# CIN tower kernel: tidying of the staged weight views and of the GpSimd helper for the layer-0 remainder rows

A Trainium2 kernel in raw Bass, reviewed for correctness before it was run.

## The reference

~~~python
import numpy as np
import jax
import jax.numpy as jnp
def _softmax(x, axis=-1):
    return jax.nn.softmax(x, axis=axis)
def _gelu(x):
    return jax.nn.gelu(x, approximate=True)
def _silu(x):
    return jax.nn.silu(x)
def _sigmoid(x):
    return jax.nn.sigmoid(x)
def _layernorm(x, axis=-1, eps=1e-05):
    m = jnp.mean(x, axis=axis, keepdims=True)
    v = jnp.var(x, axis=axis, keepdims=True)
    return (x - m) / jnp.sqrt(v + eps)
def _scatter_add(tgt, idx, src, axis=0):
    return tgt.at[idx].add(src)
def _segment_sum(src, seg, n):
    return jax.ops.segment_sum(src, seg, n)
kernel_name = 'mk_dlrm_tower_d1_rec_r8_a4b44a'
def setup_inputs(seed: int=0):
    np.random.seed(seed)
    _w = jnp.asarray
    def _rec_inputs():
        import jax
        import jax.numpy as jnp
        _tk = jax.random.key(seed)
        dense_ctx = jax.random.normal(jax.random.fold_in(_tk, 190), (512, 16), jnp.float32)
        ids = jnp.stack([jax.random.randint(jax.random.fold_in(_tk, 200 + f), (512,), 0, v, jnp.int32) for f, v in enumerate([1000, 12500, 1250, 12500, 12500, 1000, 1250, 1000, 125000, 125000, 12500, 12500, 125000, 1250, 1250, 12500, 125000, 1250, 12500, 12500, 1250, 1250, 1000, 1000, 1250, 12500, 1000, 1250, 125000, 1000, 1000, 12500])], axis=1)
        tbl_0 = 0.05 * jax.random.normal(jax.random.fold_in(_tk, 500 + 0), (1000, 16), jnp.float32)
        tbl_1 = 0.05 * jax.random.normal(jax.random.fold_in(_tk, 500 + 1), (12500, 16), jnp.float32)
        tbl_2 = 0.05 * jax.random.normal(jax.random.fold_in(_tk, 500 + 2), (1250, 16), jnp.float32)
        tbl_3 = 0.05 * jax.random.normal(jax.random.fold_in(_tk, 500 + 3), (12500, 16), jnp.float32)
        tbl_4 = 0.05 * jax.random.normal(jax.random.fold_in(_tk, 500 + 4), (12500, 16), jnp.float32)
        tbl_5 = 0.05 * jax.random.normal(jax.random.fold_in(_tk, 500 + 5), (1000, 16), jnp.float32)
        tbl_6 = 0.05 * jax.random.normal(jax.random.fold_in(_tk, 500 + 6), (1250, 16), jnp.float32)
        tbl_7 = 0.05 * jax.random.normal(jax.random.fold_in(_tk, 500 + 7), (1000, 16), jnp.float32)
        tbl_8 = 0.05 * jax.random.normal(jax.random.fold_in(_tk, 500 + 8), (125000, 16), jnp.float32)
        tbl_9 = 0.05 * jax.random.normal(jax.random.fold_in(_tk, 500 + 9), (125000, 16), jnp.float32)
        tbl_10 = 0.05 * jax.random.normal(jax.random.fold_in(_tk, 500 + 10), (12500, 16), jnp.float32)
        tbl_11 = 0.05 * jax.random.normal(jax.random.fold_in(_tk, 500 + 11), (12500, 16), jnp.float32)
        tbl_12 = 0.05 * jax.random.normal(jax.random.fold_in(_tk, 500 + 12), (125000, 16), jnp.float32)
        tbl_13 = 0.05 * jax.random.normal(jax.random.fold_in(_tk, 500 + 13), (1250, 16), jnp.float32)
        tbl_14 = 0.05 * jax.random.normal(jax.random.fold_in(_tk, 500 + 14), (1250, 16), jnp.float32)
        tbl_15 = 0.05 * jax.random.normal(jax.random.fold_in(_tk, 500 + 15), (12500, 16), jnp.float32)
        tbl_16 = 0.05 * jax.random.normal(jax.random.fold_in(_tk, 500 + 16), (125000, 16), jnp.float32)
        tbl_17 = 0.05 * jax.random.normal(jax.random.fold_in(_tk, 500 + 17), (1250, 16), jnp.float32)
        tbl_18 = 0.05 * jax.random.normal(jax.random.fold_in(_tk, 500 + 18), (12500, 16), jnp.float32)
        tbl_19 = 0.05 * jax.random.normal(jax.random.fold_in(_tk, 500 + 19), (12500, 16), jnp.float32)
        tbl_20 = 0.05 * jax.random.normal(jax.random.fold_in(_tk, 500 + 20), (1250, 16), jnp.float32)
        tbl_21 = 0.05 * jax.random.normal(jax.random.fold_in(_tk, 500 + 21), (1250, 16), jnp.float32)
        tbl_22 = 0.05 * jax.random.normal(jax.random.fold_in(_tk, 500 + 22), (1000, 16), jnp.float32)
        tbl_23 = 0.05 * jax.random.normal(jax.random.fold_in(_tk, 500 + 23), (1000, 16), jnp.float32)
        tbl_24 = 0.05 * jax.random.normal(jax.random.fold_in(_tk, 500 + 24), (1250, 16), jnp.float32)
        tbl_25 = 0.05 * jax.random.normal(jax.random.fold_in(_tk, 500 + 25), (12500, 16), jnp.float32)
        tbl_26 = 0.05 * jax.random.normal(jax.random.fold_in(_tk, 500 + 26), (1000, 16), jnp.float32)
        tbl_27 = 0.05 * jax.random.normal(jax.random.fold_in(_tk, 500 + 27), (1250, 16), jnp.float32)
        tbl_28 = 0.05 * jax.random.normal(jax.random.fold_in(_tk, 500 + 28), (125000, 16), jnp.float32)
        tbl_29 = 0.05 * jax.random.normal(jax.random.fold_in(_tk, 500 + 29), (1000, 16), jnp.float32)
        tbl_30 = 0.05 * jax.random.normal(jax.random.fold_in(_tk, 500 + 30), (1000, 16), jnp.float32)
        tbl_31 = 0.05 * jax.random.normal(jax.random.fold_in(_tk, 500 + 31), (12500, 16), jnp.float32)
        _rk = jax.random.fold_in(_tk, 7)
        W_top1 = 0.0606339 * jax.random.normal(jax.random.fold_in(_tk, 801), (272, 512), jnp.float32)
        W_top2 = 0.0441942 * jax.random.normal(jax.random.fold_in(_tk, 802), (512, 256), jnp.float32)
        W_top3 = 0.0625 * jax.random.normal(jax.random.fold_in(_tk, 803), (256, 1), jnp.float32)
        b_top1 = jnp.zeros((512,), jnp.float32)
        b_top2 = jnp.zeros((256,), jnp.float32)
        return (dense_ctx, ids, tbl_0, tbl_1, tbl_2, tbl_3, tbl_4, tbl_5, tbl_6, tbl_7, tbl_8, tbl_9, tbl_10, tbl_11, tbl_12, tbl_13, tbl_14, tbl_15, tbl_16, tbl_17, tbl_18, tbl_19, tbl_20, tbl_21, tbl_22, tbl_23, tbl_24, tbl_25, tbl_26, tbl_27, tbl_28, tbl_29, tbl_30, tbl_31, W_top1, b_top1, W_top2, b_top2, W_top3)
    dense_ctx, ids, tbl_0, tbl_1, tbl_2, tbl_3, tbl_4, tbl_5, tbl_6, tbl_7, tbl_8, tbl_9, tbl_10, tbl_11, tbl_12, tbl_13, tbl_14, tbl_15, tbl_16, tbl_17, tbl_18, tbl_19, tbl_20, tbl_21, tbl_22, tbl_23, tbl_24, tbl_25, tbl_26, tbl_27, tbl_28, tbl_29, tbl_30, tbl_31, W_top1, b_top1, W_top2, b_top2, W_top3 = _rec_inputs()
    def _L0_rec_setup():
        import jax, jax.numpy as jnp
        import numpy as np
        NUM_FIELDS = 32
        EMBED_DIM = 16
        BATCH = 512
        CROSS_SIZES = [128, 128, 128]
        def _cin_forward(x, Ws, bs):
            x0 = x
            h = x
            xs = []
            n_layers = len(Ws)
            for i in range(n_layers):
                B, F, E = x0.shape
                G = h.shape[1]
                z = (x0[:, :, None, :] * h[:, None, :, :]).reshape(B, F * G, E)
                y = jax.nn.relu(jnp.einsum('oc,bce->boe', Ws[i], z) + bs[i][None, :, None])
                if i != n_layers - 1:
                    half = y.shape[1] // 2
                    x_keep, h = (y[:, :half, :], y[:, half:, :])
                else:
                    x_keep, h = (y, y)
                xs.append(x_keep)
            return jnp.sum(jnp.concatenate(xs, axis=1), axis=2)
        key = jax.random.key(seed)
        ks = jax.random.split(key, 8)
        x = jax.random.normal(ks[0], (BATCH, NUM_FIELDS, EMBED_DIM), dtype=jnp.float32)
        prev = NUM_FIELDS
        inp = {'x': x}
        for i, cs in enumerate(CROSS_SIZES):
            in_ch = NUM_FIELDS * prev
            scale = 1.0 / np.sqrt(in_ch)
            inp[f'W{i}'] = jax.random.uniform(ks[1 + 2 * i], (cs, in_ch), dtype=jnp.float32, minval=-scale, maxval=scale)
            inp[f'b{i}'] = jax.random.uniform(ks[2 + 2 * i], (cs,), dtype=jnp.float32, minval=-scale, maxval=scale)
            prev = cs // 2
        return inp
    _L0_rec_all = _L0_rec_setup()
    _L0_rec_in = {k: v for k, v in _L0_rec_all.items() if k in ('W0', 'b0', 'W1', 'b1', 'W2', 'b2')}
    del _L0_rec_all
    return {'dense_ctx': dense_ctx, 'ids': ids, 'tbl_0': tbl_0, 'tbl_1': tbl_1, 'tbl_2': tbl_2, 'tbl_3': tbl_3, 'tbl_4': tbl_4, 'tbl_5': tbl_5, 'tbl_6': tbl_6, 'tbl_7': tbl_7, 'tbl_8': tbl_8, 'tbl_9': tbl_9, 'tbl_10': tbl_10, 'tbl_11': tbl_11, 'tbl_12': tbl_12, 'tbl_13': tbl_13, 'tbl_14': tbl_14, 'tbl_15': tbl_15, 'tbl_16': tbl_16, 'tbl_17': tbl_17, 'tbl_18': tbl_18, 'tbl_19': tbl_19, 'tbl_20': tbl_20, 'tbl_21': tbl_21, 'tbl_22': tbl_22, 'tbl_23': tbl_23, 'tbl_24': tbl_24, 'tbl_25': tbl_25, 'tbl_26': tbl_26, 'tbl_27': tbl_27, 'tbl_28': tbl_28, 'tbl_29': tbl_29, 'tbl_30': tbl_30, 'tbl_31': tbl_31, 'W_top1': W_top1, 'b_top1': b_top1, 'W_top2': W_top2, 'b_top2': b_top2, 'W_top3': W_top3, 'L0_rec_W0': _L0_rec_in['W0'], 'L0_rec_b0': _L0_rec_in['b0'], 'L0_rec_W1': _L0_rec_in['W1'], 'L0_rec_b1': _L0_rec_in['b1'], 'L0_rec_W2': _L0_rec_in['W2'], 'L0_rec_b2': _L0_rec_in['b2']}
def reference(dense_ctx, ids, tbl_0, tbl_1, tbl_2, tbl_3, tbl_4, tbl_5, tbl_6, tbl_7, tbl_8, tbl_9, tbl_10, tbl_11, tbl_12, tbl_13, tbl_14, tbl_15, tbl_16, tbl_17, tbl_18, tbl_19, tbl_20, tbl_21, tbl_22, tbl_23, tbl_24, tbl_25, tbl_26, tbl_27, tbl_28, tbl_29, tbl_30, tbl_31, W_top1, b_top1, W_top2, b_top2, W_top3, L0_rec_W0, L0_rec_b0, L0_rec_W1, L0_rec_b1, L0_rec_W2, L0_rec_b2):
    import jax
    import jax.numpy as jnp
    def _L0_rec_ref(x, W0, b0, W1, b1, W2, b2):
        import jax, jax.numpy as jnp
        import numpy as np
        NUM_FIELDS = 32
        EMBED_DIM = 16
        BATCH = 512
        CROSS_SIZES = [128, 128, 128]
        def _cin_forward(x, Ws, bs):
            x0 = x
            h = x
            xs = []
            n_layers = len(Ws)
            for i in range(n_layers):
                B, F, E = x0.shape
                G = h.shape[1]
                z = (x0[:, :, None, :] * h[:, None, :, :]).reshape(B, F * G, E)
                y = jax.nn.relu(jnp.einsum('oc,bce->boe', Ws[i], z) + bs[i][None, :, None])
                if i != n_layers - 1:
                    half = y.shape[1] // 2
                    x_keep, h = (y[:, :half, :], y[:, half:, :])
                else:
                    x_keep, h = (y, y)
                xs.append(x_keep)
            return jnp.sum(jnp.concatenate(xs, axis=1), axis=2)
        return _cin_forward(x, [W0, W1, W2], [b0, b1, b2])
    e = jnp.stack([tbl_0[ids[:, 0]], tbl_1[ids[:, 1]], tbl_2[ids[:, 2]], tbl_3[ids[:, 3]], tbl_4[ids[:, 4]], tbl_5[ids[:, 5]], tbl_6[ids[:, 6]], tbl_7[ids[:, 7]], tbl_8[ids[:, 8]], tbl_9[ids[:, 9]], tbl_10[ids[:, 10]], tbl_11[ids[:, 11]], tbl_12[ids[:, 12]], tbl_13[ids[:, 13]], tbl_14[ids[:, 14]], tbl_15[ids[:, 15]], tbl_16[ids[:, 16]], tbl_17[ids[:, 17]], tbl_18[ids[:, 18]], tbl_19[ids[:, 19]], tbl_20[ids[:, 20]], tbl_21[ids[:, 21]], tbl_22[ids[:, 22]], tbl_23[ids[:, 23]], tbl_24[ids[:, 24]], tbl_25[ids[:, 25]], tbl_26[ids[:, 26]], tbl_27[ids[:, 27]], tbl_28[ids[:, 28]], tbl_29[ids[:, 29]], tbl_30[ids[:, 30]], tbl_31[ids[:, 31]]], axis=1)
    z = _L0_rec_ref(e, L0_rec_W0, L0_rec_b0, L0_rec_W1, L0_rec_b1, L0_rec_W2, L0_rec_b2)
    z = z.reshape(z.shape[0], -1)
    h = jnp.concatenate([z, dense_ctx], axis=1)
    h = jnp.maximum(h @ W_top1 + b_top1, 0.0)
    h = jnp.maximum(h @ W_top2 + b_top2, 0.0)
    y = h @ W_top3
    return y
_drawn_inputs = setup_inputs
def setup_inputs(seed=0):
    import zlib
    import numpy as np
    out = dict(_drawn_inputs(seed))
    spreads = {'b_top1': (0.0, 0.357), 'b_top2': (0.0, 0.408)}
    factors = {'tbl_0': 8.0,
     'tbl_1': 8.0,
     'tbl_2': 8.0,
     'tbl_3': 8.0,
     'tbl_4': 8.0,
     'tbl_5': 8.0,
     'tbl_6': 8.0,
     'tbl_7': 8.0,
     'tbl_8': 8.0,
     'tbl_9': 8.0,
     'tbl_10': 8.0,
     'tbl_11': 8.0,
     'tbl_12': 8.0,
     'tbl_13': 8.0,
     'tbl_14': 8.0,
     'tbl_15': 8.0,
     'tbl_16': 8.0,
     'tbl_17': 8.0,
     'tbl_18': 8.0,
     'tbl_19': 8.0,
     'tbl_20': 8.0,
     'tbl_21': 8.0,
     'tbl_22': 8.0,
     'tbl_23': 8.0,
     'tbl_24': 8.0,
     'tbl_25': 8.0,
     'tbl_26': 8.0,
     'tbl_27': 8.0,
     'tbl_28': 8.0,
     'tbl_29': 8.0,
     'tbl_30': 8.0,
     'tbl_31': 8.0,
     'L0_rec_W0': 8.0,
     'L0_rec_W1': 8.0,
     'L0_rec_W2': 8.0,
     'L0_rec_b0': 4.919,
     'L0_rec_b1': 6.997,
     'L0_rec_b2': 7.302}
    for name, (base, spread) in spreads.items():
        noise = np.random.default_rng([zlib.crc32(name.encode()), seed]).standard_normal(out[name].shape)
        drawn = base * np.exp(spread * noise) if base else spread * noise
        out[name] = jnp.asarray(drawn.astype(out[name].dtype))
    for name, factor in factors.items():
        out[name] = (out[name] * factor).astype(out[name].dtype)
    return out
~~~

## The kernel before

This version passed the check below.

~~~python
from contextlib import ExitStack
import concourse.bass as bass
from concourse import mybir
F32 = mybir.dt.float32
F32R = mybir.dt.float32r
I32 = mybir.dt.int32
ALU = mybir.AluOpType
ACT = mybir.ActivationFunctionType
AX_X = mybir.AxisListType.X
P = 128
FIELDS = 32
EMB = 16
HALF = 64
COLS = 512
SAMPLES = COLS // EMB
QUARTER = P // FIELDS
LOOKUPS = SAMPLES // QUARTER
PAIR_TILES = FIELDS // 2 // QUARTER
ROWS = FIELDS + FIELDS // 2
REST = 3 * FIELDS
CROSS_TILES = FIELDS * HALF // P
UNIT = 2
UNITS = CROSS_TILES // UNIT
UNITS0 = PAIR_TILES // UNIT
SPLIT = {1: "pool", 2: "pool", 4: "dve", 5: "pool", 6: "dve"}
SPLITS = len(SPLIT)
PLAINS = UNITS - SPLITS
PLAIN_RING = 4
SPLIT_RING = 5
LAG = 2
LOW_LAG = 3
XREP_PARTS = 2
TOP_DMAS = 5
EARLY_TOPS = 3
GATHERS_BEFORE_REST = 4
CHUNK_SPLITS = 2 * SPLITS
CHUNK_PLAINS = 2 * PLAINS + UNITS0
assert 2 * CHUNK_SPLITS % SPLIT_RING == 0 and 2 * CHUNK_PLAINS % PLAIN_RING == 0
def fixed(c, value):
    return isinstance(c, int) and c == value
def cin_tower(nc, ids, table, w0a, w0b, w0_rest, w1, w2, biases, dense,
              top1, top1_bias, top2, top2_bias, top3, out):
    chunks = ids.shape[1] // LOOKUPS - 1
    batch = chunks * SAMPLES
    hidden1 = top1.shape[1]
    hidden2 = top2.shape[2]
    tiles1 = hidden1 // P
    tiles2 = hidden2 // P
    assert chunks % 2 == 0 and chunks >= 6 and batch <= COLS
    assert tiles1 == EARLY_TOPS + 1 and tiles2 <= 2
    x0_dram = nc.dram_tensor("x0_rows", (chunks, ROWS, COLS), F32, kind="Internal").ap()
    with ExitStack() as ctx:
        def sb(name, shape, dt=F32):
            return ctx.enter_context(nc.sbuf_tensor(name, shape, dt))
        def bank(name):
            return ctx.enter_context(nc.psum_tensor(name, [P, COLS], F32))
        def sem(name):
            return ctx.enter_context(nc.semaphore(name))
        idx_local = sb("idx_local", [P, (chunks + 1) * LOOKUPS], I32)
        idx_offset = idx_local[:, chunks * LOOKUPS:(chunks + 1) * LOOKUPS]
        idx = sb("idx", [P, 2, LOOKUPS], I32)
        gathered = sb("gathered", [P, 2, LOOKUPS * EMB])
        rot = sb("rot", [P, PAIR_TILES + 1, COLS])
        rest_rot = sb("rest_rot", [FIELDS, 2, COLS])
        xrep = sb("xrep", [P, 2, CROSS_TILES, COLS])
        z_plain = sb("z_plain", [P, PLAIN_RING, UNIT, COLS])
        z_whole = sb("z_whole", [P, SPLIT_RING, UNIT, COLS])
        z_high = sb("z_high", [P, SPLIT_RING, UNIT, COLS], F32R)
        z_low = sb("z_low", [P, SPLIT_RING, UNIT, COLS], F32R)
        rest_whole = sb("rest_whole", [FIELDS, COLS])
        rest_parts = sb("rest_parts", [REST, COLS], F32R)
        kept01 = sb("kept01", [P, 2, COLS])
        kept2 = sb("kept2", [P, COLS])
        w0_sb = sb("w0_sb", [P, PAIR_TILES, P])
        w0b_sb = sb("w0b_sb", [P, PAIR_TILES, P])
        w_plain = [None] + [sb(f"w{i}_plain", [P, PLAINS, UNIT, P]) for i in (1, 2)]
        w_low = [None] + [sb(f"w{i}_low", [P, SPLITS, UNIT, P], F32R) for i in (1, 2)]
        w_high = [None] + [sb(f"w{i}_high", [P, SPLITS, UNIT, P], F32R) for i in (1, 2)]
        w_rest = sb("w_rest", [REST, P])
        w_rest_parts = sb("w_rest_parts", [REST, P], F32R)
        bias_sb = sb("bias_sb", [P, 3])
        sums01 = sb("sums01", [P, batch])
        sums2 = sb("sums2", [P, batch])
        top1_bias_sb = sb("top1_bias_sb", [P, tiles1])
        top2_bias_sb = sb("top2_bias_sb", [P, tiles2])
        top3_sb = sb("top3_sb", [P, tiles2])
        out_sb = sb("out_sb", [1, batch])
        dense_sb = sb("dense_sb", [EMB, batch])
        top1d_sb = sb("top1d_sb", [EMB, hidden1])
        staging = z_whole[:].rearrange("p r u n -> p (r u n)")[:, 0:2 * SPLITS * UNIT * P]
        w_whole = [None] + [staging.rearrange("p (l j t n) -> p l j t n", l=2, j=SPLITS, t=UNIT)[:, i] for i in (0, 1)]
        spare = xrep[:, 0, :, :].rearrange("p j n -> p (j n)")
        top1_sb = spare[:, 0:2 * hidden1].rearrange("p (t n) -> p t n", t=2)
        top2_sb = spare[:, 2 * hidden1:2 * hidden1 + tiles1 * hidden2].rearrange("p (t n) -> p t n", t=tiles1)
        hid1 = z_plain[:].rearrange("p r u n -> p (r u) n")[:, 0:tiles1, 0:batch]
        hid2 = z_plain[:].rearrange("p r u n -> p (r u) n")[:, tiles1:tiles1 + tiles2, 0:batch]
        y = [bank("y0"), bank("y1"), bank("y2")]
        h = [bank("h0"), bank("h1")]
        mlp = [bank(f"mlp{i}") for i in range(EARLY_TOPS)] + [h[0]]
        ids_loaded = sem("ids_loaded")
        w0_loaded = sem("w0_loaded")
        w_loaded = [None, sem("w1_loaded"), sem("w2_loaded")]
        bias_loaded = sem("bias_loaded")
        dense_loaded = sem("dense_loaded")
        top_loaded = sem("top_loaded")
        idx_ready = sem("idx_ready")
        pool_steps = sem("pool_steps")
        rows_gathered = [sem("rows_gathered_a"), sem("rows_gathered_b")]
        x0_stored = [sem("x0_stored_a"), sem("x0_stored_b")]
        rest_loaded = sem("rest_loaded")
        rot_loaded = [sem(f"rot_loaded{k}") for k in range(UNITS0)]
        xrep_loaded = [[sem(f"xrep_loaded_{'ab'[u]}{q}") for q in range(XREP_PARTS)] for u in range(2)]
        w0_folded = sem("w0_folded")
        w_high_ready = sem("w_high_ready")
        w_low_ready = sem("w_low_ready")
        plain_made = sem("plain_made")
        plain_used = sem("plain_used")
        whole_made = sem("whole_made")
        high_made = sem("high_made")
        low_made = {"dve": sem("low_made_dve"), "pool": sem("low_made_pool")}
        split_used = sem("split_used")
        rest_made = sem("rest_made")
        rest_high = sem("rest_high")
        rest_low = sem("rest_low")
        rest_used = sem("rest_used")
        h_ready = [sem("h0_ready"), sem("h1_ready")]
        kept_ready = [sem("kept0_ready"), sem("kept1_ready"), sem("kept2_ready")]
        kept01_summed = sem("kept01_summed")
        kept2_summed = sem("kept2_summed")
        hid1_acc = sem("hid1_acc")
        hid1_ready = sem("hid1_ready")
        hid2_acc = sem("hid2_acc")
        hid2_ready = sem("hid2_ready")
        score_acc = sem("score_acc")
        score_ready = sem("score_ready")
        out_stored = sem("out_stored")
        def plain0(c, k):
            return k if fixed(c, 0) else UNITS0 + CHUNK_PLAINS * (c - 1) + PLAINS + k
        def plains_before(k):
            return sum(1 for j in range(k) if j not in SPLIT)
        def plain_number(layer, c, k):
            before = plains_before(k)
            if layer == 2:
                before += PLAINS + (0 if fixed(c, chunks - 1) else UNITS0)
            return UNITS0 + CHUNK_PLAINS * c + before
        def split_number(layer, c, k):
            before = sum(1 for j in range(k) if j in SPLIT) + (SPLITS if layer == 2 else 0)
            return CHUNK_SPLITS * c + before
        def low_number(layer, c, k):
            same = [j for j in sorted(SPLIT) if SPLIT[j] == SPLIT[k]]
            return 2 * len(same) * c + (len(same) if layer == 2 else 0) + same.index(k)
        def plain_slot(layer, u, c, k):
            at = k if layer == 0 and fixed(c, 0) else (
                plain0(u, k) if layer == 0 and u else
                plain0(2, k) if layer == 0 else plain_number(layer, c if fixed(c, chunks - 1) else u, k))
            return at % PLAIN_RING
        def split_slot(layer, u, k):
            return split_number(layer, u, k) % SPLIT_RING
        def over_chunks(eng, pair):
            pair(0, 1, True, False)
            with eng.Fori(1, chunks // 2 - 1) as i:
                pair(2 * i, i + 1, False, False)
            pair(chunks - 2, chunks // 2, False, True)
        block = ctx.enter_context(nc.Block())
        @block.sync
        def _(sp):
            sp.dma_start(idx_local[:], ids).then_inc(ids_loaded, 16)
            sp.dma_start(w0_sb[:], w0a).then_inc(w0_loaded, 16)
            sp.dma_start(w0b_sb[:], w0b).then_inc(w0_loaded, 16)
            for part in range(3):
                sp.dma_start(w_rest[FIELDS * part:FIELDS * (part + 1), :], w0_rest).then_inc(w0_loaded, 16)
            sp.dma_start(bias_sb[:], biases).then_inc(bias_loaded, 16)
            for layer, w in ((1, w1), (2, w2)):
                sp.dma_start(w_whole[layer], w[:, PLAINS:UNITS]).then_inc(w_loaded[layer], 16)
                sp.dma_start(w_plain[layer][:], w[:, 0:PLAINS]).then_inc(w_loaded[layer], 16)
            sp.dma_start(dense_sb[:], dense).then_inc(dense_loaded, 16)
            sp.dma_start(top1d_sb[:], top1[2 * P:2 * P + EMB, :]).then_inc(dense_loaded, 16)
            def store_x0(c, u, n):
                sp.wait_ge(rows_gathered[u], 16 * LOOKUPS * n)
                rows = x0_dram[c].rearrange("f (s n) -> (f s) n", s=QUARTER)
                sp.dma_start(rows[0:P, :], gathered[:, u, :]).then_inc(x0_stored[u], 16)
                sp.dma_start(rows[P:ROWS * QUARTER, :], gathered[0:P // 2, u, :]).then_inc(x0_stored[u], 16)
            def load_rot(c, u, n, start):
                sp.wait_ge(x0_stored[u], 32 * n)
                if not start:
                    sp.wait_ge(rest_made, c)
                    sp.wait_ge(plain_made, plain0(c - 1, UNITS0))
                at = x0_dram[c]
                def window(first_row, *dims):
                    return bass.AP(tensor=at.tensor, offset=at[first_row:first_row + 1, :].offset,
                                   ap=[[COLS * step, count] for step, count in dims] + [[1, COLS]])
                sp.dma_start(rest_rot[:], window(0, (1, FIELDS), (FIELDS // 2, 2))).then_inc(rest_loaded, 16)
                sp.dma_start(rot[:, 0, :], window(0, (1, FIELDS), (0, QUARTER))).then_inc(rot_loaded[0], 16)
                for k in range(UNITS0):
                    sp.dma_start(rot[:, 1 + UNIT * k:1 + UNIT * (k + 1), :],
                                 window(UNIT * k, (1, FIELDS), (PAIR_TILES, QUARTER), (1, UNIT))
                                 ).then_inc(rot_loaded[k], 16)
            def load_xrep(c, u, n, first):
                if not first:
                    sp.wait_ge(plain_made, plain_number(2, c - 2, UNITS))
                    sp.wait_ge(whole_made, split_number(2, c - 2, UNITS))
                per = CROSS_TILES // XREP_PARTS
                for q in range(XREP_PARTS):
                    for half in range(2):
                        win = x0_dram[c][2 * per * q + half:2 * per * q + half + 1, :]
                        src = bass.AP(tensor=win.tensor, offset=win.offset,
                                      ap=[[0, HALF], [2 * COLS, per], [1, COLS]])
                        sp.dma_start(xrep[HALF * half:HALF * (half + 1), u, per * q:per * (q + 1), :],
                                     src).then_inc(xrep_loaded[u][q], 16)
            def pair(c, n, first, last):
                for u in range(2):
                    store_x0(c + u, u, n)
                    load_rot(c + u, u, n, first and u == 0)
                    load_xrep(c + u, u, n, first)
            over_chunks(sp, pair)
            sp.dma_start(top1_bias_sb[:], top1_bias).then_inc(top_loaded, 16)
            sp.dma_start(top2_bias_sb[:], top2_bias).then_inc(top_loaded, 16)
            sp.dma_start(top3_sb[:], top3).then_inc(top_loaded, 16)
            sp.wait_ge(plain_made, plain_number(2, chunks - 2, UNITS))
            sp.wait_ge(whole_made, split_number(2, chunks - 2, UNITS))
            sp.dma_start(top1_sb, top1[0:2 * P, :].rearrange("(t p) n -> p t n", t=2)).then_inc(top_loaded, 16)
            sp.dma_start(top2_sb, top2).then_inc(top_loaded, 16)
            sp.wait_ge(score_ready, 1)
            sp.dma_start(out, out_sb[:]).then_inc(out_stored, 16)
            sp.wait_ge(out_stored, 16)
        def make_rest_low(eng, ns, c):
            eng.wait_ge(rest_high, 3 * c + 1)
            ns.tensor_tensor(out=rest_parts[0:FIELDS, :], in0=rest_whole[:],
                             in1=rest_parts[0:FIELDS, :].bitcast(F32),
                             op=ALU.subtract).then_inc(rest_low, 1)
        def make_low(eng, ns, who, layer, c, u, k):
            slot = split_slot(layer, u, k)
            eng.wait_ge(high_made, split_number(layer, c, k) + 1)
            ns.tensor_tensor(out=z_low[:, slot, :, :], in0=z_whole[:, slot, :, :],
                             in1=z_high[:, slot, :, :].bitcast(F32),
                             op=ALU.subtract).then_inc(low_made[who], 1)
        @block.gpsimd
        def _(pool):
            def begin_gathers(c, u, n):
                if not fixed(n, 0):
                    pool.wait_ge(x0_stored[u], 32 * n)
                    pool.sem_inc(pool_steps, 1)
                pool.wait_ge(ids_loaded, 16)
                nc.gpsimd.tensor_tensor(out=idx[:, u, :],
                                        in0=idx_local[:, bass.ds(c * LOOKUPS, LOOKUPS)],
                                        in1=idx_offset, op=ALU.add).then_inc(idx_ready, 1)
                pool.wait_ge(idx_ready, c + 1)
                pool.sem_inc(pool_steps, 1)
            def gather(u, q):
                nc.gpsimd.indirect_dma_start(
                    out=gathered[:, u, q * EMB:(q + 1) * EMB], out_offset=None, in_=table,
                    in_offset=bass.IndirectOffsetOnAxis(ap=idx[:, u, q:q + 1], axis=0),
                ).then_inc(rows_gathered[u], 16)
            def pair(c0, n, first, last):
                for u in range(2):
                    c = c0 + u
                    if not last:
                        begin_gathers(c + 2, u, n)
                    for k in sorted(SPLIT):
                        if SPLIT[k] == "pool":
                            make_low(pool, nc.gpsimd, "pool", 1, c, u, k)
                    if not last:
                        for q in range(GATHERS_BEFORE_REST):
                            gather(u, q)
                    if not (last and u == 1):
                        make_rest_low(pool, nc.gpsimd, c + 1)
                    if not last:
                        for q in range(GATHERS_BEFORE_REST, LOOKUPS):
                            gather(u, q)
                    for k in sorted(SPLIT):
                        if SPLIT[k] == "pool":
                            make_low(pool, nc.gpsimd, "pool", 2, c, u, k)
            for u in range(2):
                begin_gathers(u, u, 0)
                for q in range(LOOKUPS):
                    gather(u, q)
            make_rest_low(pool, nc.gpsimd, 0)
            over_chunks(pool, pair)
        @block.vector
        def _(dve):
            dve.wait_ge(w0_loaded, 16 * 5)
            nc.vector.tensor_tensor(out=w0_sb[:], in0=w0_sb[:], in1=w0b_sb[:], op=ALU.add).then_inc(w0_folded, 1)
            dve.wait_ge(w_high_ready, 1)
            nc.vector.tensor_tensor(out=w_rest_parts[2 * FIELDS:REST, :], in0=w_rest[2 * FIELDS:REST, :],
                                    in1=w_rest_parts[2 * FIELDS:REST, :].bitcast(F32),
                                    op=ALU.subtract).then_inc(w_low_ready, 1)
            for layer in (1, 2):
                for j, k in enumerate(sorted(SPLIT)):
                    dve.wait_ge(w_high_ready, 1 + (layer - 1) * SPLITS + j + 1)
                    nc.vector.tensor_tensor(out=w_low[layer][:, j, :, :],
                                            in0=w_whole[layer][:, j, :, :],
                                            in1=w_high[layer][:, j, :, :].bitcast(F32),
                                            op=ALU.subtract).then_inc(w_low_ready, 1)
            def make_layer0(c, u):
                dve.wait_ge(rest_loaded, 16 * (c + 1))
                if not fixed(c, 0):
                    dve.wait_ge(rest_low, c)
                    dve.wait_ge(rest_high, 3 * c)
                nc.vector.tensor_tensor(out=rest_whole[:], in0=rest_rot[:, 1, :],
                                        in1=rest_rot[:, 0, :], op=ALU.mult).then_inc(rest_made, 1)
                for k in range(UNITS0):
                    dve.wait_ge(rot_loaded[k], (32 if k == 0 else 16) * (c + 1))
                    if not fixed(c, 0):
                        dve.wait_ge(plain_used, plain0(c, k) - PLAIN_RING + 1)
                    nc.vector.tensor_tensor(
                        out=z_plain[:, plain_slot(0, u, c, k), :, :],
                        in0=rot[:, 1 + UNIT * k:1 + UNIT * (k + 1), :],
                        in1=rot[:, 0:1, :].to_broadcast([P, UNIT, COLS]),
                        op=ALU.mult).then_inc(plain_made, 1)
            def make_unit(layer, c, u, k, start):
                if k in SPLIT:
                    number = split_number(layer, c, k)
                    out, made = z_whole[:, split_slot(layer, u, k), :, :], whole_made
                    if not (start and number < SPLIT_RING):
                        l2, c2, k2 = earlier_split(layer, c, k)
                        dve.wait_ge(low_made[SPLIT[k2]], low_number(l2, c2, k2) + 1)
                else:
                    number = plain_number(layer, c, k)
                    out, made = z_plain[:, plain_slot(layer, u, c, k), :, :], plain_made
                    if not (start and number < PLAIN_RING):
                        dve.wait_ge(plain_used, number - PLAIN_RING + 1)
                nc.vector.tensor_tensor(
                    out=out, in0=xrep[:, u, UNIT * k:UNIT * (k + 1), :],
                    in1=h[layer - 1][:].unsqueeze(1).to_broadcast([P, UNIT, COLS]),
                    op=ALU.mult).then_inc(made, 1)
            def earlier_split(layer, c, k):
                order = [(layer_, k_) for layer_ in (1, 2) for k_ in sorted(SPLIT)]
                at = order.index((layer, k)) - SPLIT_RING
                back = 0
                while at < 0:
                    at += len(order)
                    back += 1
                return order[at][0], c - back, order[at][1]
            def sum_kept(c, u):
                cols = bass.ds(c * SAMPLES, SAMPLES)
                dve.wait_ge(kept_ready[0], c + 1)
                dve.wait_ge(kept_ready[1], c + 1)
                nc.vector.tensor_reduce(out=sums01[:, cols],
                                        in_=kept01[:, u, :].rearrange("p (s e) -> p s e", e=EMB),
                                        axis=AX_X, op=ALU.add).then_inc(kept01_summed, 1)
                dve.wait_ge(kept_ready[2], c + 1)
                nc.vector.tensor_reduce(out=sums2[:, cols], in_=kept2[:].rearrange("p (s e) -> p s e", e=EMB),
                                        axis=AX_X, op=ALU.add).then_inc(kept2_summed, 1)
            def make_layer(layer, c, u, n, start):
                dve.wait_ge(h_ready[layer - 1], 2 * (c + 1))
                due = []
                for k in range(UNITS):
                    if layer == 1 and k % (UNITS // XREP_PARTS) == 0:
                        q = k // (UNITS // XREP_PARTS)
                        dve.wait_ge(xrep_loaded[u][q], 32 * n)
                    make_unit(layer, c, u, k, start)
                    for j in [j for j in due if k - j >= LAG or k == UNITS - 1]:
                        make_low(dve, nc.vector, "dve", layer, c, u, j)
                        due.remove(j)
                    if SPLIT.get(k) == "dve":
                        due.append(k)
                assert not due
            def pair(c0, n, first, last):
                for u in range(2):
                    c = c0 + u
                    start = first and u == 0
                    end = last and u == 1
                    make_layer(1, c, u, n, start)
                    if not end:
                        make_layer0(c + 1, 1 - u)
                    if not start:
                        sum_kept(c - 1, 1 - u)
                    make_layer(2, c, u, n, False)
            make_layer0(0, 0)
            over_chunks(dve, pair)
            sum_kept(chunks - 1, 1)
            dve.wait_ge(score_acc, 1)
            nc.vector.tensor_copy(out_sb[:], y[2][0:1, 0:batch]).then_inc(score_ready, 1)
        @block.tensor
        def _(pe):
            def layer0(c, u):
                if not fixed(c, 0):
                    pe.wait_ge(h_ready[0], 2 * c)
                    pe.wait_ge(kept_ready[0], c)
                for k in range(UNITS0):
                    pe.wait_ge(plain_made, plain0(c, k) + 1)
                    for t in range(UNIT):
                        last = nc.tensor.matmul(y[0][:], w0_sb[:, UNIT * k + t, :],
                                                z_plain[:, plain_slot(0, u, c, k), t, :],
                                                start=k + t == 0, stop=False)
                    last.then_inc(plain_used, 1)
                pe.wait_ge(rest_low, c + 1)
                pe.wait_ge(rest_high, 3 * (c + 1))
                nc.tensor.matmul(y[0][:], w_rest_parts[:], rest_parts[:],
                                 start=False, stop=True).then_inc(rest_used, 1)
            def low_product(layer, c, u, k):
                pe.wait_ge(low_made[SPLIT[k]], low_number(layer, c, k) + 1)
                slot = split_slot(layer, u, k)
                for t in range(UNIT):
                    last = nc.tensor.matmul(y[layer][:], w_high[layer][:, sorted(SPLIT).index(k), t, :],
                                            z_low[:, slot, t, :], start=False, stop=False)
                last.then_inc(split_used, 1)
            def cross(layer, c, u, start):
                if not start:
                    if layer == 1:
                        pe.wait_ge(h_ready[1], 2 * c)
                    pe.wait_ge(kept_ready[layer], c)
                due = []
                for k in range(UNITS):
                    if k in SPLIT:
                        pe.wait_ge(high_made, split_number(layer, c, k) + 1)
                        slot = split_slot(layer, u, k)
                        j = sorted(SPLIT).index(k)
                        for t in range(UNIT):
                            nc.tensor.matmul(y[layer][:], w_high[layer][:, j, t, :], z_high[:, slot, t, :],
                                             start=False, stop=False)
                            nc.tensor.matmul(y[layer][:], w_low[layer][:, j, t, :], z_high[:, slot, t, :],
                                             start=False, stop=False)
                    else:
                        pe.wait_ge(plain_made, plain_number(layer, c, k) + 1)
                        if k == UNITS - 1:
                            for j in due:
                                low_product(layer, c, u, j)
                            due = []
                        for t in range(UNIT):
                            last = nc.tensor.matmul(y[layer][:], w_plain[layer][:, plains_before(k), t, :],
                                                    z_plain[:, plain_slot(layer, u, c, k), t, :],
                                                    start=k + t == 0, stop=k == UNITS - 1 and t == UNIT - 1)
                        last.then_inc(plain_used, 1)
                    for j in [j for j in due if k - j >= LOW_LAG]:
                        low_product(layer, c, u, j)
                        due.remove(j)
                    if k in SPLIT:
                        due.append(k)
            def pair(c0, n, first, last):
                for u in range(2):
                    c = c0 + u
                    start = first and u == 0
                    cross(1, c, u, start)
                    if not (last and u == 1):
                        layer0(c + 1, 1 - u)
                    if last and u == 1:
                        top_first(slice(0, batch - SAMPLES), chunks - 1)
                    cross(2, c, u, start)
            def top_dense(t):
                nc.tensor.matmul(mlp[t][:, 0:batch], top1d_sb[:, P * t:P * (t + 1)], dense_sb[:],
                                 start=True, stop=False)
            def top_first(cols, summed):
                pe.wait_ge(top_loaded, 16 * TOP_DMAS)
                pe.wait_ge(kept01_summed, summed)
                for t in range(tiles1):
                    if t >= EARLY_TOPS and summed < chunks:
                        top_dense(t)
                    nc.tensor.matmul(mlp[t][:, cols], top1_sb[:, 0, P * t:P * (t + 1)], sums01[:, cols],
                                     start=False, stop=False)
            pe.wait_ge(dense_loaded, 32)
            for t in range(EARLY_TOPS):
                top_dense(t)
            pe.wait_ge(w0_folded, 1)
            pe.wait_ge(w_low_ready, 1)
            layer0(0, 0)
            pe.wait_ge(w_low_ready, 1 + 2 * SPLITS)
            over_chunks(pe, pair)
            top_first(slice(batch - SAMPLES, batch), chunks)
            pe.wait_ge(kept2_summed, chunks)
            for t in range(tiles1):
                nc.tensor.matmul(mlp[t][:, 0:batch], top1_sb[:, 1, P * t:P * (t + 1)], sums2[:],
                                 start=False, stop=True).then_inc(hid1_acc, 1)
            for t in range(tiles2):
                for k in range(tiles1):
                    pe.wait_ge(hid1_ready, k + 1)
                    last = nc.tensor.matmul(y[t][:, 0:batch], top2_sb[:, k, P * t:P * (t + 1)], hid1[:, k, :],
                                            start=k == 0, stop=k == tiles1 - 1)
                last.then_inc(hid2_acc, 1)
            for k in range(tiles2):
                pe.wait_ge(hid2_ready, k + 1)
                last = nc.tensor.matmul(y[2][0:1, 0:batch], top3_sb[:, k:k + 1], hid2[:, k, :],
                                        start=k == 0, stop=k == tiles2 - 1)
            last.then_inc(score_acc, 1)
        @block.scalar
        def _(act):
            def relu(dst, src, bias):
                return nc.scalar.activation(dst, src, ACT.Relu, bias=bias)
            def round_high(dst, src):
                return nc.scalar.activation(dst, src, ACT.Copy)
            def make_high(layer, c, u, k, start):
                act.wait_ge(whole_made, split_number(layer, c, k) + 1)
                if not (start and split_number(layer, c, k) < SPLIT_RING):
                    act.wait_ge(split_used, split_number(layer, c, k) - SPLIT_RING + 1)
                slot = split_slot(layer, u, k)
                round_high(z_high[:, slot, :, :], z_whole[:, slot, :, :]).then_inc(high_made, 1)
            def make_rest_high(c, parts):
                if 0 in parts:
                    act.wait_ge(rest_made, c + 1)
                    if not fixed(c, 0):
                        act.wait_ge(rest_used, c)
                for part in parts:
                    round_high(rest_parts[FIELDS * part:FIELDS * (part + 1), :],
                               rest_whole[:]).then_inc(rest_high, 1)
            def evacuate(layer, c, u, rest_of=None):
                if layer == 0:
                    act.wait_ge(rest_used, c + 1)
                else:
                    act.wait_ge(plain_used, plain_number(1, c, UNITS))
                up = slice(HALF, P)
                bias = bias_sb[up, layer:layer + 1]
                relu(h[layer][up, :], y[layer][up, :], bias).then_inc(h_ready[layer], 1)
                relu(h[layer][0:HALF, :], y[layer][up, :], bias).then_inc(h_ready[layer], 1)
                if rest_of is not None:
                    make_rest_high(rest_of, (1, 2))
                if layer == 0 and not (fixed(c, 0) or fixed(c, 1)):
                    act.wait_ge(kept01_summed, c - 1)
                relu(kept01[HALF * layer:HALF * (layer + 1), u, :], y[layer][0:HALF, :],
                     bias_sb[0:HALF, layer:layer + 1]).then_inc(kept_ready[layer], 1)
            def evacuate2(c):
                act.wait_ge(plain_used, plain_number(2, c, UNITS))
                if not fixed(c, 0):
                    act.wait_ge(kept2_summed, c)
                relu(kept2[:], y[2][:], bias_sb[:, 2:3]).then_inc(kept_ready[2], 1)
            def pair(c0, n, first, last):
                for u in range(2):
                    c = c0 + u
                    start = first and u == 0
                    end = last and u == 1
                    for j, k in enumerate(sorted(SPLIT)):
                        make_high(1, c, u, k, start)
                        if j == 1 and not start:
                            evacuate2(c - 1)
                    if not end:
                        make_rest_high(c + 1, (0,))
                    evacuate(1, c, u, None if end else c + 1)
                    for j, k in enumerate(sorted(SPLIT)):
                        make_high(2, c, u, k, False)
                        if j == 1 and not end:
                            evacuate(0, c + 1, 1 - u)
            act.wait_ge(w0_loaded, 16 * 5)
            round_high(w_rest_parts[:], w_rest[:]).then_inc(w_high_ready, 1)
            for layer in (1, 2):
                act.wait_ge(w_loaded[layer], 32)
                for j, k in enumerate(sorted(SPLIT)):
                    round_high(w_high[layer][:, j, :, :],
                               w_whole[layer][:, j, :, :]).then_inc(w_high_ready, 1)
            act.wait_ge(bias_loaded, 16)
            make_rest_high(0, (0, 1, 2))
            evacuate(0, 0, 0)
            over_chunks(act, pair)
            evacuate2(chunks - 1)
            act.wait_ge(top_loaded, 16 * TOP_DMAS)
            for t in range(tiles1):
                act.wait_ge(hid1_acc, t + 1)
                relu(hid1[:, t, :], mlp[t][:, 0:batch], top1_bias_sb[:, t:t + 1]).then_inc(hid1_ready, 1)
            for t in range(tiles2):
                act.wait_ge(hid2_acc, t + 1)
                relu(hid2[:, t, :], y[t][:, 0:batch], top2_bias_sb[:, t:t + 1]).then_inc(hid2_ready, 1)
_INS = ["ids", "table", "w0a", "w0b", "w0_rest", "w1", "w2", "biases", "dense",
        "top1", "top1_bias", "top2", "top2_bias", "top3"]
def _laid_out(inputs):
    import numpy as np
    f = {k: np.asarray(v) for k, v in inputs.items()}
    a = {}
    tables = [f[f"tbl_{i}"] for i in range(FIELDS)]
    starts = np.cumsum([0] + [t.shape[0] for t in tables[:-1]])
    batch = f["ids"].shape[0]
    chunks = batch // SAMPLES
    rows = f["ids"].T.reshape(FIELDS, chunks, QUARTER, LOOKUPS).transpose(0, 2, 1, 3).reshape(P, -1)
    offsets = np.repeat(starts.astype(rows.dtype), QUARTER * LOOKUPS).reshape(P, LOOKUPS)
    a["ids"] = np.concatenate([rows, offsets], axis=1)
    a["table"] = np.concatenate(tables, axis=0)
    w0 = f["L0_rec_W0"].reshape(P, FIELDS, FIELDS)
    g, k, t = np.meshgrid(np.arange(FIELDS), np.arange(QUARTER), np.arange(PAIR_TILES), indexing="ij")
    other = (g + PAIR_TILES * k + t) % FIELDS
    a["w0a"] = w0[:, g, other].reshape(P, P, PAIR_TILES).transpose(1, 2, 0)
    w0b = w0[:, other, g]
    w0b[:, :, 0, 0] = 0
    a["w0b"] = w0b.reshape(P, P, PAIR_TILES).transpose(1, 2, 0)
    g = np.arange(FIELDS)
    a["w0_rest"] = w0[:, g, (g + FIELDS // 2) % FIELDS].T
    for i in (1, 2):
        w = f[f"L0_rec_W{i}"].reshape(P, UNITS, UNIT, P).transpose(3, 1, 2, 0)
        a[f"w{i}"] = w[:, [k for k in range(UNITS) if k not in SPLIT] + sorted(SPLIT)]
    a["biases"] = np.stack([f[f"L0_rec_b{i}"] for i in range(3)], axis=1)
    a["dense"] = f["dense_ctx"].T
    a["top1"] = f["W_top1"]
    a["top1_bias"] = f["b_top1"].reshape(-1, P).T
    a["top2"] = f["W_top2"].reshape(-1, P, f["W_top2"].shape[1]).transpose(1, 0, 2)
    a["top2_bias"] = f["b_top2"].reshape(-1, P).T
    a["top3"] = f["W_top3"].reshape(-1, P).T
    return {k: np.ascontiguousarray(v) for k, v in a.items()}
def kernel(**inputs):
    import numpy as np
    import concourse.bacc as bacc
    from concourse.bass_utils import run_bass_kernel_spmd
    laid = _laid_out(inputs)
    batch = np.asarray(inputs["ids"]).shape[0]
    nc = bacc.Bacc("TRN2", target_bir_lowering=False, num_devices=1)
    args = [nc.dram_tensor(name, laid[name].shape, mybir.dt.from_np(laid[name].dtype),
                           kind="ExternalInput").ap() for name in _INS]
    out = nc.dram_tensor("score", (1, batch), F32, kind="ExternalOutput").ap()
    cin_tower(nc, *args, out)
    r = run_bass_kernel_spmd(nc, [{name: laid[name] for name in _INS}], core_ids=[0])
    return r.results[0]["score"].reshape(batch, 1)
~~~

## The change

The change simplifies two pieces of a hand-synchronised kernel. The weights to be split are staged inside `z_whole`; the five-dimensional view of that area is now built once and indexed for layer 1 and layer 2. The helper that forms the low part of the remainder rows serves only the GpSimd stream, so it moves into that block and loses its engine parameters. The instruction streams are meant to stay as they were.

~~~diff
--- before.py
+++ after.py
@@ -87,9 +87,10 @@
         out_sb = sb("out_sb", [1, batch])
         dense_sb = sb("dense_sb", [EMB, batch])
         top1d_sb = sb("top1d_sb", [EMB, hidden1])
         staging = z_whole[:].rearrange("p r u n -> p (r u n)")[:, 0:2 * SPLITS * UNIT * P]
-        w_whole = [None] + [staging.rearrange("p (l j t n) -> p l j t n", l=2, j=SPLITS, t=UNIT)[:, i] for i in (0, 1)]
+        staging = staging.rearrange("p (l j t n) -> p l j t n", l=2, j=SPLITS, t=UNIT)
+        w_whole = [None, staging[:, 0], staging[:, 1]]
         spare = xrep[:, 0, :, :].rearrange("p j n -> p (j n)")
         top1_sb = spare[:, 0:2 * hidden1].rearrange("p (t n) -> p t n", t=2)
         top2_sb = spare[:, 2 * hidden1:2 * hidden1 + tiles1 * hidden2].rearrange("p (t n) -> p t n", t=tiles1)
         hid1 = z_plain[:].rearrange("p r u n -> p (r u) n")[:, 0:tiles1, 0:batch]
@@ -222,21 +223,21 @@
             sp.dma_start(top2_sb, top2).then_inc(top_loaded, 16)
             sp.wait_ge(score_ready, 1)
             sp.dma_start(out, out_sb[:]).then_inc(out_stored, 16)
             sp.wait_ge(out_stored, 16)
-        def make_rest_low(eng, ns, c):
-            eng.wait_ge(rest_high, 3 * c + 1)
-            ns.tensor_tensor(out=rest_parts[0:FIELDS, :], in0=rest_whole[:],
-                             in1=rest_parts[0:FIELDS, :].bitcast(F32),
-                             op=ALU.subtract).then_inc(rest_low, 1)
         def make_low(eng, ns, who, layer, c, u, k):
             slot = split_slot(layer, u, k)
             eng.wait_ge(high_made, split_number(layer, c, k) + 1)
             ns.tensor_tensor(out=z_low[:, slot, :, :], in0=z_whole[:, slot, :, :],
                              in1=z_high[:, slot, :, :].bitcast(F32),
                              op=ALU.subtract).then_inc(low_made[who], 1)
         @block.gpsimd
         def _(pool):
+            def make_rest_low(c):
+                pool.wait_ge(rest_high, 3 * c + 1)
+                nc.gpsimd.tensor_tensor(out=rest_parts[0:FIELDS, :], in0=rest_whole[:],
+                                        in1=rest_parts[0:FIELDS, :].bitcast(F32),
+                                        op=ALU.subtract).then_inc(rest_low, 1)
             def begin_gathers(c, u, n):
                 if not fixed(n, 0):
                     pool.wait_ge(x0_stored[u], 32 * n)
                     pool.sem_inc(pool_steps, 1)
@@ -262,9 +263,9 @@
                     if not last:
                         for q in range(GATHERS_BEFORE_REST):
                             gather(u, q)
                     if not (last and u == 1):
-                        make_rest_low(pool, nc.gpsimd, c + 1)
+                        make_rest_low(c + 1)
                     if not last:
                         for q in range(GATHERS_BEFORE_REST, LOOKUPS):
                             gather(u, q)
                     for k in sorted(SPLIT):
@@ -273,9 +274,9 @@
             for u in range(2):
                 begin_gathers(u, u, 0)
                 for q in range(LOOKUPS):
                     gather(u, q)
-            make_rest_low(pool, nc.gpsimd, 0)
+            make_rest_low(0)
             over_chunks(pool, pair)
         @block.vector
         def _(dve):
             dve.wait_ge(w0_loaded, 16 * 5)
~~~

## The check

The check is the build for the chip, then a run in the instruction-level simulator with its race detector on. The run must end, and the outputs must be finite and agree with the reference within bounds. The ways it can end:

A. it passes
B. a data race: two accesses to the same memory (SBUF, PSUM or DRAM) that nothing orders, a PSUM bank conflict among them
C. a semaphore race: a wait that different increments can meet, or an increment or clear that is not ordered with a wait and can change what the wait sees
D. deadlock or hang: instructions wait on each other for ever, whether the build finds the cycle, the simulator stops, or the run times out
E. NaN or inf turns up in an output or on the way
F. wrong values: finite, but they differ from the reference by more than the check allows
G. a read of memory that was never written or still holds another tile's data, or an access out of bounds
H. the build refuses the kernel: no space, an operand or instruction that the hardware rules do not allow, or a check of the builder such as low-precision accumulation
I. the chip stops the program with an error

## The review, before the run

The earlier version passed, so the question is whether any emitted instruction, address, wait or increment differs.

**Staged weight views.** `z_whole` has 5·2·512 = 5120 elements per partition, and the slice takes 2·5·2·128 = 2560. The rearrange with `l=2, j=SPLITS, t=UNIT` leaves n = 128.
- `staging[:, 0]` covers elements 0–1279 and `staging[:, 1]` covers 1280–2559. These are the regions the old comprehension gave for i = 0 and 1.
- Each is `[128, 5, 2, 128]` and matches `w[:, PLAINS:UNITS]` (3 to 8) in the DMA.
- The list still holds None at index 0, so `w_whole[layer]` with layer 1 or 2 selects the same view.
- The rebound name `staging` has no later reader. It is a view, so SBUF use is unchanged.

**Ordering around the staging area.** The DMA fills it and ScalarE waits `act.wait_ge(w_loaded[layer], 32)`, which covers both DMAs on that semaphore. VectorE then waits `1 + (layer - 1) * SPLITS + j + 1`, running from 2 to 11, against 1 + 10 increments of `w_high_ready`. The first `z_whole` product follows those ten subtractions on VectorE and stands behind its wait on `h_ready[0]`, which ScalarE raises only after TensorE has waited for `plain_made` increments that VectorE issues after the subtractions, so no staged weight is overwritten early.

**Moved helper: names and arguments.** `make_rest_low` had two callers, both in the GpSimd block, and both passed `pool, nc.gpsimd`. Both now pass only the chunk. VectorE calls only `make_low`, which stays outside with its old signature. The helper is defined before `pair` and before the prologue call, so the closure resolves. Operands, `ALU.subtract` and the `rest_low` increment are the same.

**Counts on the remainder path.** There are 512/32 = 16 chunks.
- GpSimd issues one call in the prologue and one per chunk except the last, giving 16 increments of `rest_low`.
- TensorE waits for c + 1, at most 16. VectorE waits for c before rewriting `rest_whole`.
- `rest_high` gains three per chunk, with part 0 first. The wait `3 * c + 1` therefore means that part 0 of chunk c is rounded.
- `rest_parts[0:FIELDS, :]` is rewritten in place by GpSimd. TensorE reads it after `rest_low` and `3 * (c + 1)`, and ScalarE rewrites it only after `act.wait_ge(rest_used, c)`.
- VectorE also waits `rest_high` at 3c, so parts 1 and 2 have finished reading `rest_whole`.

**Place in the GpSimd stream.** Both calls sit where they did: after the first four gathers inside `pair`, and after the sixteen prologue gathers. Gather order, `idx_ready`, `pool_steps` and the `low_made` counts are untouched. No new cross-engine cycle can form.

**Rings.** Each chunk has 10 splits and 8 plain units. Two chunks give 20 and 16, multiples of 5 and 4, so slots repeat correctly over `Fori` trips. Nothing here changed.

**PSUM.** Three `y`, two `h` and three `mlp` banks make eight. Matmul start flags and evacuation waits are unchanged.

**Operand rules.** GpSimd still touches only SBUF in this helper. Both inputs start at partition 0, and the float32r tile is read through `.bitcast(F32)` as before.

**Numerics.** The products are still low·high, high·high and high·low on the three 32-row parts. The staged views keep the j order used by `w_high` and `w_low`.

The place that deserves the least trust is the re-indexing of `staging`, since a wrong view there would corrupt weights silently. The offsets above show that it is identical.

Chances: A 97%, B 0.5%, C 0.3%, D 0.4%, E 0.2%, F 0.6%, G 0.3%, H 0.6%, I 0.1%.

Forecast: A.

## The result

The version passed the check.

## Which parts matter

Each of these was run through the same check:

- the change without its part at lines 91 to 91 (from `w_whole = [None] + [staging.rearrange("p (l j t n) -> p l j t n", l=2,`) of the kernel before: passed the check
- the change without its part at lines 226 to 230 (from `def make_rest_low(eng, ns, c):`) of the kernel before: passed the check

## Why

The version passed. By reading, the change emits the same work as the version that passed before it. It rewrites Python around two constructs and leaves every operand, wait and increment as it was.

**Staged weights.** The slice of `z_whole` holds `2 * SPLITS * UNIT * P` = 2·5·2·128 = 2560 elements per partition. The rearrange now runs once, with l = 2 outermost. So `staging[:, 0]` covers elements 0–1279 and `staging[:, 1]` covers 1280–2559, which is what the old comprehension indexed for i = 0 and 1. The leading None in `w_whole = [None, staging[:, 0], staging[:, 1]]` keeps layers 1 and 2 on those entries.

Three users take the view through the same name: the load `sp.dma_start(w_whole[layer], w[:, PLAINS:UNITS])`, ScalarE's `round_high`, and VectorE's subtraction. ScalarE waits `act.wait_ge(w_loaded[layer], 32)`, the full count of the two loads on that semaphore. VectorE waits for values 2 to 11 of `w_high_ready`, which receives 1 + 10 increments. VectorE's first `z_whole` product stands after its ten subtractions and behind its wait on `h_ready[0]`, which ScalarE raises only after TensorE has waited for `plain_made` increments that VectorE issues after the subtractions, so the staged weights have been used by both engines before they are overwritten.

A slip that would have hurt is taking `staging[:, 0]` twice. The two weight loads are issued with no wait between them, so layer 2's load could overwrite bytes ScalarE still has to read for layer 1. That would be a race or wrong weights (not run). Dropping the None would leave no entry for layer 2 and stop the trace (not run). Swapping the two entries would be harmless by reading, because all three users would follow it (not run).

**The remainder helper.** Both old calls passed `pool, nc.gpsimd`, and the new body names exactly those. It is defined in the GpSimd block ahead of both calls. Of the two helpers VectorE uses only `make_low`, which stays outside with its parameters.

The wait `pool.wait_ge(rest_high, 3 * c + 1)` means part 0 of chunk c is rounded. ScalarE rounds only after `act.wait_ge(rest_made, c + 1)`, so `rest_whole` is complete by then too. The subtraction rewrites part 0 in place and raises `rest_low`. TensorE waits `pe.wait_ge(rest_low, c + 1)` before reading, and ScalarE rewrites part 0 only after `act.wait_ge(rest_used, c)`.

With 16 chunks there is one call in the prologue and fifteen in the pairs. That makes 16 increments against a largest wait of 16.

Weakening the wait to `3 * c` would let GpSimd read part 0 before it is rounded for chunk c (not run). Leaving one call with the old three arguments would stop the trace (not run).

**What the runs decide.** The change without the new staging lines passed. The change without the part that removes the outer helper also passed. Neither part is needed to make the other work.

**What they do not settle.** No instruction dump of the two versions is shown, so the claim that the streams are identical rests on reading. It is not stated whether the second run also restored the old call lines. If it kept the new ones, the inner helper simply hid the unused outer one.

## On a chip

No run on a chip is shown, so the pass leaves open the chip's own numerics and timing, for instance what ScalarE's copy into float32r gives there; nothing shown answers that. The Trainium skill's GPSIMD page warns that consecutive Pool instructions do not order the eight cores against each other; by the code, the moved helper does not depend on such order, since its inputs come from VectorE and ScalarE behind `rest_high`.

## The review in hindsight

The forecast of A was right. Two steps decided it. The first was working out the element ranges, 0–1279 and 1280–2559, and matching the shape `[128, 5, 2, 128]` to the load. The second was listing the callers of `make_rest_low` and finding that both passed `pool, nc.gpsimd`. The count of 16 `rest_low` increments against a largest wait of 16 then checked the totals on that semaphore.

One sentence was too broad: "a wrong view there would corrupt weights silently". The load, ScalarE and VectorE all go through `w_whole[layer]`, so by reading, swapping the two entries, which all three would follow, does no harm. Views that overlap are a real danger, and so is a missing entry, but a missing entry would not be silent. This did not affect the forecast.

## What to carry to other kernels

When a refactor hoists a view or moves a helper, compute the old and new element ranges and list every caller with its arguments; then compare operands, position in the stream, waits and increments one by one. For a staging area shared by a load and two engines, check first that its sub-views do not overlap, since the loads may be in flight together. Check also that a helper moved into one engine's block has no caller left in another.
